# A change to a kernel

A Trainium2 kernel in raw Bass. Each change is traced through the code before it is run; then its result is given, and at the end why.

## The inputs

The reference program's inputs, by name, type and shape:

~~~text
x: float32 [8, 512, 512]
ctx_1024: float32 [8, 120, 512]
mask_Bx1xSxS2_ik1: int32 [8, 1, 512, 120]
L0_xattn_wq: float32 [512, 512]
L0_xattn_bq: float32 [512]
L0_xattn_wk: float32 [512, 512]
L0_xattn_bk: float32 [512]
L0_xattn_wv: float32 [512, 512]
L0_xattn_bv: float32 [512]
L0_xattn_wo: float32 [512, 512]
L0_xattn_bo: float32 [512]
L0_ffn_w1: float32 [2048, 512]
L0_ffn_b1: float32 [2048]
L0_ffn_w2: float32 [512, 2048]
L0_ffn_b2: float32 [512]
~~~

## The kernel

This version passes the check below. Parts that the changes do not touch are left out, as marked.

~~~python
from contextlib import ExitStack
import concourse.bass as bass
from concourse import mybir
ALU = mybir.AluOpType
ACT = mybir.ActivationFunctionType
F32 = mybir.dt.float32
F32R = mybir.dt.float32r
BF16 = mybir.dt.bfloat16
I32 = mybir.dt.int32
AX_X = mybir.AxisListType.X
P = 128
LN_EPS = 1e-5
RMS_EPS = 1e-5
QUANT_FLOOR = 1e-5
QMAX = 127.0
MASKED_SCORE = 1e-9
MAGIC = 12582912.0
def xattn_bitffn_kernel(nc, x, ctx_in, mask, wq, bq, wk, bk, wv, bv, wo, bo, w1, b1, w2, b2, out):
    NB, S, D = x.shape
    S2 = ctx_in.shape[1]
    F = w1.shape[0]
    HD = 32
    HG = P // HD
    G = D // P
    T = S // P
    KD = D // P
    KF = F // P
    U = G * T
    CH = 512
    FC = F // CH
    GK = HG * S2
    SCALE = float(HD) ** -0.5
    assert S == CH and D == CH and GK <= CH and T == G and FC == 4 and KF == 16
    with ExitStack() as stack:
        def sb(name, shape, dt=F32):
            return stack.enter_context(nc.sbuf_tensor(name, shape, dt))
        def psum(name, shape, dt=F32):
            return stack.enter_context(nc.psum_tensor(name, shape, dt))
        def sem(name):
            return stack.enter_context(nc.semaphore(name))
# ... lines 41 to 64 left out
        x2 = sb("x2", [P, T, D])
# ... lines 66 to 69 left out
        v_s = sb("v_s", [S2, D])
# ... lines 71 to 74 left out
        ctxT = prob[:, 2].rearrange("p (k c) -> p k c", k=KD)
        oT_h = sb("oT_h", [P, G, S], F32R)
        oT_l = sb("oT_l", [P, G, S], F32R)
        nmax = sb("nmax", [P, 4, HG])
        psums = sb("psums", [P, 4, HG])
        pinv = sb("pinv", [P, 4, HG])
        bn1 = sb("bn1", [P, T, 6])
        mv1 = sb("mv1", [P, T, 2])
        veps1 = sb("veps1", [P, T])
        rstd1 = sb("rstd1", [P, T])
        bn2 = sb("bn2", [P, T, 6])
        mv2 = sb("mv2", [P, T, 2])
        ln2 = sb("ln2", [P, 5, T])
        y = sb("y", [P, T, D])
        yq = sb("yq", [P, 4, T])
        y_deq = sb("y_deq", [P, T])
        q_x = sb("q_x", [P, T, D], BF16)
        q_xT = sb("q_xT", [P, KD, P], BF16)
        hs = sb("hs", [P, 7, T])
        h_deq = sb("h_deq", [P, T])
        q_h = sb("q_h", [P, F], BF16)
        q_hT = sb("q_hT", [P, KF, P], BF16)
        ones = q_hT[:, 0:2].rearrange("p k q -> p (k q)").bitcast(F32)
        ps_s = [psum(f"ps_s{i}", [P, CH]) for i in range(3)]
        ps_t = [psum(f"ps_t{i}", [P, CH]) for i in range(2)]
        ps_a = psum("ps_a", [P, CH])
        ps_f = [psum(f"ps_f{i}", [P, CH]) for i in range(2)]
        names = """wq_in wk_in wv_in wo_in piece0_in piece1_in wq_high wq_split wo_high wo_split bias_in bias_col_in x_loaded res_loaded ctx_loaded mask_loaded out0 out1
            consts_pool consts_dve waits_over bias_ready
            w_abs_done w_sum_full w_clipped w_magic wT_full wT_evac w_stats kblk_zero xT_low oT_low
            ln1_part ln1_stats ln1_veps ln1_rstd xn_ready xres_ready hidden_ready
            kv_full kv_evac pt_full pt_evac qo_full qo_evac
            sc_full sc_masked sc_max exp_done inv_ready prob_ready
            wo_full x2_ready ln2_part ln2_stats ln2_math
            y_ready y_abs y_scales y_magic qx_ready x2b2_ready
            f_full f_evac gelu_done sq_done h_abs h_rms h_scales h_magic qh_ready""".split()
        s = {n: sem(n) for n in names}
        per = dict(x_loaded=16, res_loaded=16, ctx_loaded=16, mask_loaded=16, out0=32, out1=32,
                   ln1_part=T, ln1_stats=T, ln1_veps=1, ln1_rstd=1, xn_ready=T, xres_ready=T, hidden_ready=1,
                   kv_full=3, kv_evac=3, pt_full=KD + U, pt_evac=KD + U, qo_full=2 * G, qo_evac=2 * G, xT_low=KD, oT_low=G,
                   sc_full=U, sc_masked=U, sc_max=U, exp_done=U, inv_ready=U, prob_ready=U,
                   wo_full=T, x2_ready=T, ln2_part=T, ln2_stats=T, ln2_math=6,
                   y_ready=T, y_abs=T, y_scales=6, y_magic=T, qx_ready=T, x2b2_ready=T,
                   f_full=8 * T, f_evac=8 * T, gelu_done=T, sq_done=T, h_abs=T, h_rms=2 * T, h_scales=4 * T,
                   h_magic=T, qh_ready=T)
        credit = dict(f_evac=2, qh_ready=2, out0=16, out1=16)
        def wait(eng, name, batch, k):
            v = batch * per[name] + (k + credit.get(name, 0))
            if not isinstance(v, int) or v > 0:
                eng.wait_ge(s[name], v)
        def wait_apart(eng, name, batch, k):
            v = batch * per[name] + (k + credit.get(name, 0))
            if isinstance(v, int):
                eng.wait_ge(s[name], v)
            else:
                eng.wait_ge(s[name], v).then_inc(s["waits_over"], 1)
        LAG = 3
        QO = [("q", 0), ("q", 1), ("q", 2), ("o", 0), ("q", 3), ("o", 1), ("o", 2), ("o", 3)]
        FU = []
# ... lines 134 to 141 left out
        WP = 4
# ... lines 143 to 146 left out
        def _(sp):
# ... lines 148 to 175 left out
            def prefetch(a):
                wait(sp, "pt_full", a, KD)
                sp.dma_start(xn[:], x_v[bass.ds(a + 1, 1)].rearrange("a p t d -> (a p) t d")
                             ).then_inc(s["x_loaded"], 16)
            def prefetch_ctx_and_mask(a):
                wait(sp, "sc_full", a, U)
                sp.dma_start(ctx_s, ctx_in[bass.ds(a + 1, 1)].rearrange("a k d -> (a k) d")
                             ).then_inc(s["ctx_loaded"], 16)
                wait(sp, "sc_masked", a, U)
                sp.dma_start(hidden_key[:], mask_v[bass.ds(a + 1, 1)].rearrange("a p t k -> (a p) t k")
                             ).then_inc(s["mask_loaded"], 16)
            def prefetch_residual(a):
                wait(sp, "x2b2_ready", a, T)
                sp.dma_start(x2[:], x_v[bass.ds(a + 1, 1)].rearrange("a p t d -> (a p) t d")
                             ).then_inc(s["res_loaded"], 16)
            def store(b):
                for t in range(T):
                    wait(sp, "f_evac", b, FU.index(("y", t, 0)) + 1)
                    sp.dma_start(out_v[bass.ds(b, 1), t].rearrange("a p d -> (a p) d"), y[:, t]
                                 ).then_inc(s[f"out{t % 2}"], 16)
            for n in range(2, 2 * WP):
                load_piece(n)
            prefetch(0)
            for n in range(2 * WP, 4 * WP):
                load_piece(n)
            prefetch_ctx_and_mask(0)
            with sp.Fori(0, NB - 2) as b:
                prefetch_residual(b)
                prefetch(b + 1)
                store(b)
                prefetch_ctx_and_mask(b + 1)
            prefetch_residual(NB - 2)
            store(NB - 2)
            store(NB - 1)
            wait(sp, "out0", NB - 1, per["out0"])
            wait(sp, "out1", NB - 1, per["out1"])
        @block.tensor
        def _(pe):
            def sum_weights():
                pe.wait_ge(s["w_abs_done"], 2 * WP)
                nc.tensor.matmul(ps_f[0][:, 0:2 * WP], ones, w_abs[:].rearrange("p m j -> p (m j)"),
                                 start=True, stop=True).then_inc(s["w_sum_full"], 1)
            def transpose_piece(n):
                m, j = divmod(n, WP)
# ... lines 220 to 231 left out
            def product3(bank, k, kinds, last_k):
                for i, (a, b) in enumerate(kinds):
                    last = nc.tensor.matmul(bank, a, b, start=(k == 0 and i == 0), stop=(last_k and i == 2))
                return last
            def f_bank(b, use):
                n = FU.index(use)
                wait(pe, "f_evac", b, n - 1)
                return ps_f[n % 2]
            def ffn_xT(b, t):
                wait(pe, "qx_ready", b, t + 1)
                bank = f_bank(b, ("xT", t, 0))[:].bitcast(BF16)
                for k in range(KD):
                    last = nc.tensor.transpose(bank[:, k * P:(k + 1) * P], q_x[:, t, k * P:(k + 1) * P], ident_b[:])
                last.then_inc(s["f_full"], 1)
            def ffn_up(b, t):
                wait(pe, "f_evac", b, FU.index(("xT", t, 0)) + 1)
                for c in range(FC):
                    bank = f_bank(b, ("z", t, c))
                    for k in range(KD):
                        last = nc.tensor.matmul(bank[:], q_xT[:, k], w1T[:, k, c * CH:(c + 1) * CH],
                                                start=(k == 0), stop=(k == KD - 1))
                    last.then_inc(s["f_full"], 1)
            def ffn_hT(b, t):
                wait(pe, "qh_ready", b, t + 1)
                for j in range(2):
                    bank = f_bank(b, ("hT", t, j))[:].bitcast(BF16)
                    for i in range(8):
                        f = 8 * j + i
                        last = nc.tensor.transpose(bank[:, i * P:(i + 1) * P], q_h[:, f * P:(f + 1) * P],
                                                   ident_b[:])
                    last.then_inc(s["f_full"], 1)
            def ffn_down(b, t):
                wait(pe, "f_evac", b, FU.index(("hT", t, 1)) + 1)
                bank = f_bank(b, ("y", t, 0))
                for f in range(KF):
                    last = nc.tensor.matmul(bank[:], q_hT[:, f], w2T[:, f], start=(f == 0), stop=(f == KF - 1))
                last.then_inc(s["f_full"], 1)
            def ffn_piece(b, u):
                t, piece = divmod(u, 4)
                if piece == 1:
                    ffn_xT(b, t)
                elif piece == 2:
                    ffn_up(b, t)
                    if t > 0:
                        ffn_hT(b, t - 1)
                elif piece == 3 and t > 0:
                    ffn_down(b, t - 1)
            def a_bank_free(a, n):
                wait(pe, "qo_evac", a, n)
                what, g = QO[n - 1]
                if what == "o":
                    wait(pe, "oT_low", a if n >= 1 else a - 1, g + 1)
            def project_q(a, g):
                n = QO.index(("q", g))
                a_bank_free(a, n)
                if g == 0:
                    wait(pe, "xT_low", a, KD)
                for k in range(KD):
                    wh, wl = wq_h[:, k, g * P:(g + 1) * P], wq_l[:, k, g * P:(g + 1) * P]
                    last = product3(ps_a[:], k, ((wh, xnT_h[:, k]), (wh, xnT_l[:, k]), (wl, xnT_h[:, k])),
                                    k == KD - 1)
                last.then_inc(s["qo_full"], 1)
            def transpose_xn(a, blocks):
                wait(pe, "xn_ready", a, T)
                for k in blocks:
# ... lines 297 to 299 left out
                    for t in range(T):
                        last = nc.tensor.transpose(ps_t[k % 2][:, t * P:(t + 1) * P], xn[:, t, k * P:(k + 1) * P],
                                                   ident[:])
                    last.then_inc(s["pt_full"], 1)
            def before_units(a, first):
                wait(pe, "ctx_loaded", a, 16)
                wait(pe, "x2_ready", a - 1, 2)
                for k in range(KD):
                    last = nc.tensor.transpose(ps_s[2][:, k * S2:(k + 1) * S2], ctx_s[:, k * P:(k + 1) * P],
                                               ident[0:S2, 0:S2])
                last.then_inc(s["kv_full"], 1)
                if first:
                    pe.wait_ge(s["wq_split"], 1)
                project_q(a, 0)
                wait(pe, "kv_evac", a, 1)
                wait(pe, "x2_ready", a - 1, T)
                if first:
                    pe.wait_ge(s["wk_in"], 16)
                    pe.wait_ge(s["wv_in"], 16)
                for g in range(G):
                    for k in range(KD):
                        last = nc.tensor.matmul(ps_s[0][:, g * S2:(g + 1) * S2], wk_s[:, k, g * P:(g + 1) * P],
                                                ctxT[:, k], start=(k == 0), stop=(k == KD - 1))
                last.then_inc(s["kv_full"], 1)
                for k in range(KD):
                    last = nc.tensor.matmul(ps_s[1][0:S2, :], ctxT[:, k], wv_s[:, k], start=(k == 0),
                                            stop=(k == KD - 1))
                last.then_inc(s["kv_full"], 1)
            def scores(a, u):
                g, t = divmod(u, T)
                if u < 2:
                    wait(pe, "kv_evac", a, u + 2)
                elif u >= 3:
                    wait(pe, "exp_done", a, u - 2)
                if t == 0:
                    wait(pe, "qo_evac", a, QO.index(("q", g)) + 1)
                nc.tensor.matmul(ps_s[u % 3][:, 0:GK], qT[:, g, t * P:(t + 1) * P], kblk[:, g],
                                 start=True, stop=True).then_inc(s["sc_full"], 1)
            def transpose_probs(a, u):
                n = KD + u
                wait(pe, "prob_ready", a, u + 1)
                wait(pe, "pt_evac", a, n - 1)
                if u < 2:
                    wait(pe, "xT_low", a, KD)
                for i in range(HG):
                    last = nc.tensor.transpose(ps_t[n % 2][0:S2, i * P:(i + 1) * P],
                                               prob[:, u % 4, i * S2:(i + 1) * S2], ident[:])
                last.then_inc(s["pt_full"], 1)
            def attend(a, g):
                n = QO.index(("o", g))
                a_bank_free(a, n)
                wait(pe, "pt_evac", a, KD + T * (g + 1))
                for i in range(HG):
                    h = g * HG + i
                    last = nc.tensor.matmul(ps_a[i * HD:(i + 1) * HD, :], v_s[:, h * HD:(h + 1) * HD],
                                            probT[0:S2, g % 2, i], start=True, stop=True)
                last.then_inc(s["qo_full"], 1)
# ... lines 357 to 371 left out
            def step(b, attention=True, ffn=True, first=False, more=True):
                a = b + 1
                if attention:
                    before_units(a, first)
                for u in range(U):
                    g, t = divmod(u, T)
                    if attention:
                        scores(a, u)
                    if ffn:
                        ffn_piece(b, u)
                    if first and u == U // 2:
                        sum_weights()
                    if first and u > U // 2:
                        transpose_piece(u - U // 2 - 1)
                    if attention:
                        if t == 0 and g + 1 < G:
                            project_q(a, g + 1)
                        if u >= LAG:
                            transpose_probs(a, u - LAG)
                        if t == 3 and g > 0:
                            attend(a, g - 1)
                if first:
                    transpose_piece(2 * WP - 1)
                if attention:
                    for u in range(U - LAG, U):
                        transpose_probs(a, u)
                    if more:
                        transpose_xn(a + 1, (0, 1))
                    attend(a, G - 1)
                    if more:
                        transpose_xn(a + 1, (2, 3))
                    project_out(a, (0, 1), first)
                if ffn:
                    ffn_hT(b, T - 1)
                    ffn_down(b, T - 1)
                if attention:
                    project_out(a, (2, 3), first)
# ... lines 409 to 417 left out
        def _(act):
            def evac_pt(a, n):
# ... lines 420 to 422 left out
                else:
                    g, t = divmod(n - KD, T)
                    nc.scalar.copy(probT[0:S2, g % 2, :, t * P:(t + 1) * P],
                                   ps_t[n % 2][0:S2, :].rearrange("p (h q) -> p h q", h=HG)
                                   ).then_inc(s["pt_evac"], 1)
            def evac_qo(a, what, g):
                n = QO.index((what, g))
                wait(act, "qo_full", a, n + 1)
                if what == "q":
                    nc.scalar.activation(qT[:, g], ps_a[:], ACT.Identity, bias=bq_col[:, g:g + 1],
                                         scale=SCALE).then_inc(s["qo_evac"], 1)
                else:
                    nc.scalar.activation(oT_h[:, g], ps_a[:], ACT.Identity, bias=bv_col[:, g:g + 1]
                                         ).then_inc(s["qo_evac"], 1)
            def exps(a, u):
                wait(act, "sc_max", a, u + 1)
                for i in range(HG):
                    last = nc.scalar.activation(prob[:, u % 4, i * S2:(i + 1) * S2],
                                                ps_s[u % 3][:, i * S2:(i + 1) * S2], ACT.Exp,
                                                bias=nmax[:, u % 4, i:i + 1], accum_out=psums[:, u % 4, i:i + 1])
                last.then_inc(s["exp_done"], 1)
            def gelu(b, t):
                wait(act, "f_evac", b, FU.index(("z", t, FC - 1)) + 1)
                nc.scalar.activation(hid[:, t % 2], hid[:, t % 2], ACT.Gelu).then_inc(s["gelu_done"], 1)
            def square_h(b, t):
                wait(act, "gelu_done", b, t + 1)
                if t > 0:
                    wait(act, "f_full", b, FU.index(("hT", t - 1, 1)) + 1)
# ... lines 451 to 459 left out
            def evac_piece(n):
                m, j = divmod(n, WP)
                for q in range(4):
                    i = 4 * n + q
                    act.wait_ge(s["wT_full"], i + 1)
                    if m == 0:
                        dst, src = w1T[:, q, j * CH:(j + 1) * CH], ps_f[i % 2][:]
                    else:
                        dst = w2T[:, 4 * q:4 * q + 4, j * P:(j + 1) * P]
                        src = ps_f[i % 2][:].rearrange("p (c d) -> p c d", c=4)
                    nc.scalar.activation(dst, src, ACT.Copy, bias=-MAGIC).then_inc(s["wT_evac"], 1)
            def step(b, attention=True, ffn=True, more=True, first=False):
                a = b + 1
                if attention:
                    evac_qo(a, "q", 0)
                for u in range(U):
                    g, t = divmod(u, T)
                    if attention:
                        exps(a, u)
                    if ffn and t == 0 and g > 0:
                        square_h(b, g - 1)
                    if ffn and t == 3:
                        gelu(b, g)
                    if first and u < U // 2:
                        sum_abs(u)
                    if first and u == U // 2:
                        act.wait_ge(s["wo_in"], 16)
                        nc.scalar.copy(wo_h[:], y[:]).then_inc(s["wo_high"], 1)
                    if first and u > U // 2:
                        evac_piece(u - U // 2 - 1)
                    if attention:
                        if t == 0 and g + 1 < G:
                            evac_qo(a, "q", g + 1)
                        if u >= LAG:
                            evac_pt(a, KD + u - LAG)
                        if t == 3 and g > 0:
                            evac_qo(a, "o", g - 1)
                if ffn:
                    square_h(b, T - 1)
                if first:
                    evac_piece(2 * WP - 1)
                if attention:
                    for u in range(U - LAG, U):
                        evac_pt(a, KD + u)
                    if more:
                        evac_pt(a + 1, 0)
                        evac_pt(a + 1, 1)
                    evac_qo(a, "o", G - 1)
                    if more:
                        evac_pt(a + 1, 2)
                        evac_pt(a + 1, 3)
# ... lines 511 to 521 left out
        def _(dve):
# ... lines 523 to 545 left out
            def oT_low(a, g):
                n = QO.index(("o", g))
                wait(dve, "qo_evac", a, n + 1)
                v.scalar_tensor_tensor(oT_l[:, g], ps_a[:], bv_col[:, g:g + 1], oT_h[:, g].bitcast(F32),
                                       ALU.add, ALU.subtract).then_inc(s["oT_low"], 1)
            def ln1_stats(a, t):
                if t == 0:
                    wait(dve, "x_loaded", a, 16)
                v.bn_stats(out=bn1[:, t], in_=xn[:, t]).then_inc(s["ln1_part"], 1)
                wait_apart(dve, "ln1_part", a, t + 1)
                v.bn_aggr(out=mv1[:, t], in_=bn1[:, t]).then_inc(s["ln1_stats"], 1)
            def ln1_apply(a, t):
                wait(dve, "ln1_rstd", a, 1)
                v.tensor_scalar(xn[:, t], xn[:, t], mv1[:, t, 0:1], rstd1[:, t:t + 1], ALU.subtract, ALU.mult
                                ).then_inc(s["xn_ready"], 1)
            def hide(a):
                wait(dve, "mask_loaded", a, 16)
                v.tensor_scalar(hidden_key[:], hidden_key[:], 0.0, None, ALU.is_equal).then_inc(s["hidden_ready"], 1)
            def evac_kv(a):
                wait(dve, "kv_full", a, 2)
                for i in range(HG):
                    r = slice(i * HD, (i + 1) * HD)
                    last = v.tensor_tensor(kblk[r, :, i], ps_s[0][r, 0:G * S2].rearrange("p (g c) -> p g c", g=G),
                                           bk_col[r].unsqueeze(2).to_broadcast([HD, G, S2]), ALU.add)
                last.then_inc(s["kv_evac"], 1)
                wait(dve, "kv_full", a, 3)
                v.tensor_copy(v_s[:], ps_s[1][0:S2, :]).then_inc(s["kv_evac"], 1)
            def evac_ctx(a):
                wait(dve, "kv_full", a, 1)
                v.tensor_copy(ctxT[:], ps_s[2][:, 0:KD * S2].rearrange("p (k c) -> p k c", k=KD)
                              ).then_inc(s["kv_evac"], 1)
            def softmax_max(a, u):
                g, t = divmod(u, T)
                sc = ps_s[u % 3][:, 0:GK].rearrange("p (h c) -> p h c", h=HG)
                if u == 0:
                    wait(dve, "hidden_ready", a, 1)
                wait_apart(dve, "sc_full", a, u + 1)
                v.copy_predicated(sc, hidden_key[:, t].unsqueeze(1).to_broadcast([P, HG, S2]),
                                  masked_c[:].unsqueeze(2).to_broadcast([P, HG, S2])).then_inc(s["sc_masked"], 1)
                wait(dve, "sc_masked", a, u + 1)
                v.tensor_reduce(out=nmax[:, u % 4], in_=sc, op=ALU.max, axis=AX_X, negate=True
                                ).then_inc(s["sc_max"], 1)
            def softmax_inv(a, u):
                wait(dve, "exp_done", a, u + 1)
                v.reciprocal(pinv[:, u % 4], psums[:, u % 4]).then_inc(s["inv_ready"], 1)
            def residual(a, t):
                wait(dve, "wo_full", a, t + 1)
                wait(dve, "xres_ready", a, t + 1)
                v.tensor_tensor(x2[:, t], ps_s[(t + 1) % 3][:], x2[:, t], ALU.add).then_inc(s["x2_ready"], 1)
                wait(dve, "x2_ready", a, t + 1)
                v.bn_stats(out=bn2[:, t], in_=x2[:, t]).then_inc(s["ln2_part"], 1)
                wait_apart(dve, "ln2_part", a, t + 1)
                v.bn_aggr(out=mv2[:, t], in_=bn2[:, t]).then_inc(s["ln2_stats"], 1)
            def ln2_apply(b):
                wait(dve, "ln2_math", b, 2)
                wait(dve, "out0", b, 0)
                wait(dve, "out1", b, 0)
                for t in range(T):
                    v.tensor_scalar(y[:, t], x2[:, t], mv2[:, t, 0:1], ln2[:, 1, t:t + 1], ALU.subtract, ALU.mult
                                    ).then_inc(s["y_ready"], 1)
                for t in range(T):
                    wait(dve, "y_ready", b, t + 1)
                    v.tensor_reduce(out=yq[:, 0, t:t + 1], in_=y[:, t], op=ALU.max, axis=AX_X,
                                    apply_absolute_value=True).then_inc(s["y_abs"], 1)
            def x_scales(b):
                wait(dve, "y_abs", b, T)
                wait(dve, "ln2_math", b, 6)
                v.tensor_tensor(yq[:, 1], yq[:, 0], ln2[:, 4], ALU.mult).then_inc(s["y_scales"], 1)
                wait(dve, "y_scales", b, 1)
                v.tensor_scalar(yq[:, 1], yq[:, 1], QUANT_FLOOR, None, ALU.max).then_inc(s["y_scales"], 1)
                wait(dve, "y_scales", b, 2)
                v.reciprocal(yq[:, 2], yq[:, 1]).then_inc(s["y_scales"], 1)
                v.tensor_scalar(y_deq[:], yq[:, 1], w_deq[:, 0:1], None, ALU.mult).then_inc(s["y_scales"], 1)
                wait(dve, "y_scales", b, 4)
                v.tensor_tensor(yq[:, 3], yq[:, 2], ln2[:, 4], ALU.mult).then_inc(s["y_scales"], 1)
                wait(dve, "y_scales", b, 5)
                v.tensor_scalar(yq[:, 3], yq[:, 3], QMAX, None, ALU.mult).then_inc(s["y_scales"], 1)
            def quantize_x(b, tiles):
                wait(dve, "y_scales", b, 6)
                for t in tiles:
                    v.tensor_scalar(y[:, t], y[:, t], yq[:, 3, t:t + 1], MAGIC, ALU.mult, ALU.add
                                    ).then_inc(s["y_magic"], 1)
# ... lines 628 to 631 left out
            def evac_xT(b, t):
                bank = f_bank(b, ("xT", t, 0))[:].bitcast(BF16)
                v.tensor_copy(q_xT[:], bank[:, 0:KD * P].rearrange("p (k q) -> p k q", k=KD)
                              ).then_inc(s["f_evac"], 1)
            def evac_up(b, t):
                wait(dve, "qh_ready", b, t - 1)
                for c in range(FC):
                    bank = f_bank(b, ("z", t, c))
                    v.scalar_tensor_tensor(hid[:, t % 2, c * CH:(c + 1) * CH], bank[:], y_deq[:, t:t + 1],
                                           b1_row[:, c * CH:(c + 1) * CH], ALU.mult, ALU.add
                                           ).then_inc(s["f_evac"], 1)
            def abs_h(b, t):
                wait(dve, "gelu_done", b, t + 1)
                v.tensor_reduce(out=hs[:, 3, t:t + 1], in_=hid[:, t % 2], op=ALU.max, axis=AX_X,
                                apply_absolute_value=True).then_inc(s["h_abs"], 1)
            def quantize_h(b, t):
                wait(dve, "h_abs", b, t + 1)
                wait(dve, "h_rms", b, 2 * t + 2)
                v.tensor_scalar(hs[:, 4, t:t + 1], hs[:, 3, t:t + 1], hs[:, 2, t:t + 1], QUANT_FLOOR, ALU.mult, ALU.max
                                ).then_inc(s["h_scales"], 1)
                wait(dve, "h_scales", b, 4 * t + 1)
                v.reciprocal(hs[:, 5, t:t + 1], hs[:, 4, t:t + 1]).then_inc(s["h_scales"], 1)
                v.tensor_scalar(h_deq[:, t:t + 1], hs[:, 4, t:t + 1], w_deq[:, 1:2], None, ALU.mult
                                ).then_inc(s["h_scales"], 1)
                wait(dve, "h_scales", b, 4 * t + 3)
                v.tensor_scalar(hs[:, 6, t:t + 1], hs[:, 5, t:t + 1], hs[:, 2, t:t + 1], QMAX, ALU.mult, ALU.mult
                                ).then_inc(s["h_scales"], 1)
                wait(dve, "h_scales", b, 4 * t + 4)
                wait(dve, "sq_done", b, t + 1)
                v.tensor_scalar(hid[:, t % 2], hid[:, t % 2], hs[:, 6, t:t + 1], MAGIC, ALU.mult, ALU.add
                                ).then_inc(s["h_magic"], 1)
            def evac_hT(b, t):
                for j in range(2):
                    bank = f_bank(b, ("hT", t, j))[:].bitcast(BF16)
                    v.tensor_copy(q_hT[:, 8 * j:8 * j + 8], bank.rearrange("p (k q) -> p k q", k=8)
                                  ).then_inc(s["f_evac"], 1)
            def evac_down(b, t):
                bank = f_bank(b, ("y", t, 0))
                wait(dve, "x2b2_ready", b, t + 1)
                v.scalar_tensor_tensor(y[:, t], bank[:], h_deq[:, t:t + 1], y[:, t], ALU.mult, ALU.add
                                       ).then_inc(s["f_evac"], 1)
            def ffn_piece(b, u):
                t, piece = divmod(u, 4)
                if piece == 0 and t > 0:
                    abs_h(b, t - 1)
                elif piece == 1:
                    if t > 0:
                        quantize_h(b, t - 1)
                    evac_xT(b, t)
                elif piece == 2:
                    evac_up(b, t)
                    if t > 0:
                        evac_hT(b, t - 1)
                elif piece == 3 and t > 0:
                    evac_down(b, t - 1)
            def step(b, attention=True, ffn=True, next_ln=True, first=False):
                a = b + 1
                if attention:
                    hide(a)
                    evac_ctx(a)
                if ffn:
                    ln2_apply(b)
                if attention:
                    evac_kv(a)
                if ffn:
                    x_scales(b)
                    quantize_x(b, (0,))
                for u in range(U):
                    if attention:
                        softmax_max(a, u)
                        if u >= 1:
                            softmax_inv(a, u - 1)
                        if next_ln and 8 <= u < 12:
                            ln1_stats(a + 1, u - 8)
                        if next_ln and 12 <= u < 16:
                            ln1_apply(a + 1, u - 12)
                    if ffn and u == 0:
                        quantize_x(b, range(1, T))
                    if ffn:
                        ffn_piece(b, u)
                    if attention and u % T == 3 and u > T:
                        oT_low(a, u // T - 1)
                    if first and u == U // 2:
                        dve.wait_ge(s["wo_high"], 1)
                        v.tensor_tensor(wo_l[:], y[:], wo_h[:].bitcast(F32), ALU.subtract).then_inc(s["wo_split"], 1)
                        weight_scales()
                    if first and u >= U // 2:
                        quantize_piece(u - U // 2)
                if attention:
                    softmax_inv(a, U - 1)
                if ffn:
                    abs_h(b, T - 1)
                    quantize_h(b, T - 1)
                if attention:
                    if next_ln:
                        xT_low(a + 1, 0)
                        xT_low(a + 1, 1)
                    oT_low(a, G - 1)
                    if next_ln:
                        xT_low(a + 1, 2)
                        xT_low(a + 1, 3)
                    residual(a, 0)
                    residual(a, 1)
                if ffn:
                    evac_hT(b, T - 1)
                    evac_down(b, T - 1)
                if attention:
                    residual(a, 2)
                    residual(a, 3)
            v.memset(ones, 1.0).then_inc(s["consts_dve"], 1)
            v.memset(masked_c[:], MASKED_SCORE).then_inc(s["f_evac"], credit["f_evac"])
            v.memset(nmax[:], 0.0).then_inc(s["out0"], credit["out0"])
            v.memset(pinv[:], 0.0).then_inc(s["out1"], credit["out1"])
            v.memset(kblk[:], 0.0).then_inc(s["kblk_zero"], 1)
            for t in range(T):
                ln1_stats(0, t)
            for t in range(T):
                ln1_apply(0, t)
            for k in range(KD):
                xT_low(0, k)
            dve.wait_ge(s["bias_col_in"], 48)
            v.tensor_scalar(bq_col[:], bq_col[:], SCALE, None, ALU.mult).then_inc(s["bias_ready"], 1)
            dve.wait_ge(s["wq_high"], 1)
            v.tensor_tensor(wq_l[:], y[:], wq_h[:].bitcast(F32), ALU.subtract).then_inc(s["wq_split"], 1)
            dve.wait_ge(s["kblk_zero"], 1)
            step(-1, ffn=False, first=True)
# ... lines 758 to 763 left out
        def _(pool):
            gp = nc.gpsimd
            def ln1_math(a):
                wait_apart(pool, "ln1_stats", a, T)
                gp.tensor_scalar(veps1[:], mv1[:, :, 1], LN_EPS, 1.0, ALU.add, ALU.mult).then_inc(s["ln1_veps"], 1)
                wait(pool, "ln1_veps", a, 1)
                gp.tensor_tensor(rstd1[:], veps1[:], neg_half[:], ALU.pow).then_inc(s["ln1_rstd"], 1)
            def add_bo(a, t):
                wait(pool, "res_loaded", a, 16)
                gp.tensor_tensor(x2[:, t], x2[:, t], bo_row[:], ALU.add).then_inc(s["xres_ready"], 1)
            def ln2_math(b):
                wait_apart(pool, "ln2_stats", b, T)
                gp.tensor_scalar(ln2[:, 0], mv2[:, :, 1], LN_EPS, 1.0, ALU.add, ALU.mult).then_inc(s["ln2_math"], 1)
                wait(pool, "ln2_math", b, 1)
                gp.tensor_tensor(ln2[:, 1], ln2[:, 0], neg_half[:], ALU.pow).then_inc(s["ln2_math"], 1)
                wait(pool, "ln2_math", b, 2)
                gp.tensor_tensor(ln2[:, 2], mv2[:, :, 1], ln2[:, 1], ALU.mult).then_inc(s["ln2_math"], 1)
                wait(pool, "ln2_math", b, 3)
                gp.tensor_tensor(ln2[:, 3], ln2[:, 2], ln2[:, 1], ALU.mult).then_inc(s["ln2_math"], 1)
                wait_apart(pool, "ln2_math", b, 4)
                gp.tensor_scalar(ln2[:, 3], ln2[:, 3], RMS_EPS, 1.0, ALU.add, ALU.mult).then_inc(s["ln2_math"], 1)
                wait(pool, "ln2_math", b, 5)
                gp.tensor_tensor(ln2[:, 4], ln2[:, 3], neg_half[:], ALU.pow).then_inc(s["ln2_math"], 1)
            def round_x(b, t):
                wait_apart(pool, "y_magic", b, t + 1)
                gp.tensor_scalar(q_x[:, t], y[:, t], 1.0, -MAGIC, ALU.mult, ALU.add).then_inc(s["qx_ready"], 1)
            def add_b2(b, t):
                wait(pool, "qx_ready", b, t + 1)
                gp.tensor_tensor(y[:, t], x2[:, t], b2_row[:], ALU.add).then_inc(s["x2b2_ready"], 1)
            def normalize(a, u):
                wait(pool, "inv_ready", a, u + 1)
                pr = prob[:, u % 4].rearrange("p (h c) -> p h c", h=HG)
                gp.tensor_tensor(pr, pr, pinv[:, u % 4].unsqueeze(2).to_broadcast([P, HG, S2]), ALU.mult
                                 ).then_inc(s["prob_ready"], 1)
            def rms_h(b, t):
                wait_apart(pool, "sq_done", b, t + 1)
                gp.tensor_scalar(hs[:, 1, t:t + 1], hs[:, 0, t:t + 1], 1.0 / F, RMS_EPS, ALU.mult, ALU.add
                                 ).then_inc(s["h_rms"], 1)
                wait(pool, "h_rms", b, 2 * t + 1)
                gp.tensor_tensor(hs[:, 2, t:t + 1], hs[:, 1, t:t + 1], neg_half[:, 0:1], ALU.pow
                                 ).then_inc(s["h_rms"], 1)
            def round_h(b, t):
                wait_apart(pool, "h_magic", b, t + 1)
                gp.tensor_scalar(q_h[:], hid[:, t % 2], 1.0, -MAGIC, ALU.mult, ALU.add
                                 ).then_inc(s["qh_ready"], 1)
            def step(b, attention=True, ffn=True, next_ln=True):
                a = b + 1
                if ffn:
                    ln2_math(b)
                    for t in range(T):
                        round_x(b, t)
                for u in range(1, U + 2):
                    if attention and u <= U:
                        normalize(a, u - 1)
                    if ffn and u <= T:
                        add_b2(b, u - 1)
                    if attention and 11 <= u < 11 + T:
                        add_bo(a, u - 11)
                    if attention and next_ln and u == 12:
                        ln1_math(a + 1)
                    if ffn and u % 4 == 1 and u > 1:
                        rms_h(b, u // 4 - 1)
                        round_h(b, u // 4 - 1)
            gp.memset(ident[:], 0.0).then_inc(s["consts_pool"], 1)
            pool.wait_ge(s["consts_pool"], 1)
            gp.affine_select(out=ident[:], in_=ident[:], compare_op=ALU.not_equal, fill=1.0, base=0,
                             pattern=[[-1, P]], channel_multiplier=1).then_inc(s["consts_pool"], 1)
            pool.wait_ge(s["consts_pool"], 2)
            gp.tensor_copy(ident_b[:], ident[:]).then_inc(s["consts_pool"], 1)
            gp.memset(neg_half[:], -0.5).then_inc(s["consts_pool"], 1)
            gp.memset(hs[:, 6], 0.0).then_inc(s["qh_ready"], credit["qh_ready"])
            pool.wait_ge(s["consts_pool"], 4)
            ln1_math(0)
            pool.wait_ge(s["bias_in"], 48)
            step(-1, ffn=False)
            with pool.Fori(0, NB - 2) as b:
# ... lines 840 to 842 left out
_INS = ['x', 'ctx_1024', 'mask_Bx1xSxS2_ik1', 'L0_xattn_wq', 'L0_xattn_bq', 'L0_xattn_wk', 'L0_xattn_bk',
        'L0_xattn_wv', 'L0_xattn_bv', 'L0_xattn_wo', 'L0_xattn_bo', 'L0_ffn_w1', 'L0_ffn_b1', 'L0_ffn_w2', 'L0_ffn_b2']
_OUTS = [((8, 512, 512), 'float32')]
def kernel(**inputs):
# ... lines 847 to 852 left out
    for name in _INS:
        a = _np.ascontiguousarray(inputs[name])
        arrays[f"in_{name}_dram"] = a
        args.append(nc.dram_tensor(f"in_{name}_dram", a.shape, _mybir.dt.from_np(a.dtype), kind="ExternalInput").ap())
    for i, (shape, dtype) in enumerate(_OUTS):
        dt = _mybir.dt.from_np(_np.dtype(dtype))
        args.append(nc.dram_tensor(f"out_{i}_dram", shape, dt, kind="ExternalOutput").ap())
# ... lines 860 to 863 left out
~~~

## The check

Each version is built for the chip and then run in the instruction-level simulator with its race detector on. The run must end, and the outputs must be finite and agree with the reference within bounds. A version can fail by a data race, a semaphore race, a deadlock, NaN or inf, wrong values, a read of memory that it has not written, or a refusal by the build. The simulator fills memory that was never written with NaN and refuses most reads of bytes that still belong to an earlier tile.

## Change 1, to the kernel above

~~~diff
--- before.py
+++ after.py
@@ -84,7 +84,7 @@
         rstd1 = sb("rstd1", [P, T])
         bn2 = sb("bn2", [P, T, 6])
         mv2 = sb("mv2", [P, T, 2])
-        ln2 = sb("ln2", [P, 5, T])
+        ln2 = sb("ln2", [P, 6, T])
         y = sb("y", [P, T, D])
         yq = sb("yq", [P, 4, T])
         y_deq = sb("y_deq", [P, T])
@@ -103,7 +103,7 @@
             consts_pool consts_dve waits_over bias_ready
             w_abs_done w_sum_full w_clipped w_magic wT_full wT_evac w_stats kblk_zero xT_low oT_low
             ln1_part ln1_stats ln1_veps ln1_rstd xn_ready xres_ready hidden_ready
-            kv_full kv_evac pt_full pt_evac qo_full qo_evac
+            kv_full ctx_evac k_evac v_evac pt_full pt_evac qo_full qo_evac
             sc_full sc_masked sc_max exp_done inv_ready prob_ready
             wo_full x2_ready ln2_part ln2_stats ln2_math
             y_ready y_abs y_scales y_magic qx_ready x2b2_ready
@@ -111,9 +111,9 @@
         s = {n: sem(n) for n in names}
         per = dict(x_loaded=16, res_loaded=16, ctx_loaded=16, mask_loaded=16, out0=32, out1=32,
                    ln1_part=T, ln1_stats=T, ln1_veps=1, ln1_rstd=1, xn_ready=T, xres_ready=T, hidden_ready=1,
-                   kv_full=3, kv_evac=3, pt_full=KD + U, pt_evac=KD + U, qo_full=2 * G, qo_evac=2 * G, xT_low=KD, oT_low=G,
+                   kv_full=3, ctx_evac=1, k_evac=1, v_evac=1, pt_full=KD + U, pt_evac=KD + U, qo_full=2 * G, qo_evac=2 * G, xT_low=KD, oT_low=G,
                    sc_full=U, sc_masked=U, sc_max=U, exp_done=U, inv_ready=U, prob_ready=U,
-                   wo_full=T, x2_ready=T, ln2_part=T, ln2_stats=T, ln2_math=6,
+                   wo_full=T, x2_ready=T, ln2_part=T, ln2_stats=T, ln2_math=7,
                    y_ready=T, y_abs=T, y_scales=6, y_magic=T, qx_ready=T, x2b2_ready=T,
                    f_full=8 * T, f_evac=8 * T, gelu_done=T, sq_done=T, h_abs=T, h_rms=2 * T, h_scales=4 * T,
                    h_magic=T, qh_ready=T)
@@ -188,8 +188,8 @@
                 wait(sp, "x2b2_ready", a, T)
                 sp.dma_start(x2[:], x_v[bass.ds(a + 1, 1)].rearrange("a p t d -> (a p) t d")
                              ).then_inc(s["res_loaded"], 16)
-            def store(b):
-                for t in range(T):
+            def store(b, tiles):
+                for t in tiles:
                     wait(sp, "f_evac", b, FU.index(("y", t, 0)) + 1)
                     sp.dma_start(out_v[bass.ds(b, 1), t].rearrange("a p d -> (a p) d"), y[:, t]
                                  ).then_inc(s[f"out{t % 2}"], 16)
@@ -202,11 +202,12 @@
             with sp.Fori(0, NB - 2) as b:
                 prefetch_residual(b)
                 prefetch(b + 1)
-                store(b)
+                store(b, range(T - 1))
                 prefetch_ctx_and_mask(b + 1)
+                store(b, (T - 1,))
             prefetch_residual(NB - 2)
-            store(NB - 2)
-            store(NB - 1)
+            store(NB - 2, range(T))
+            store(NB - 1, range(T))
             wait(sp, "out0", NB - 1, per["out0"])
             wait(sp, "out1", NB - 1, per["out1"])
         @block.tensor
@@ -272,10 +273,10 @@
                     ffn_xT(b, t)
                 elif piece == 2:
                     ffn_up(b, t)
-                    if t > 0:
-                        ffn_hT(b, t - 1)
                 elif piece == 3 and t > 0:
-                    ffn_down(b, t - 1)
+                    ffn_hT(b, t - 1)
+                elif piece == 0 and t > 1:
+                    ffn_down(b, t - 2)
             def a_bank_free(a, n):
                 wait(pe, "qo_evac", a, n)
                 what, g = QO[n - 1]
@@ -311,7 +312,7 @@
                 if first:
                     pe.wait_ge(s["wq_split"], 1)
                 project_q(a, 0)
-                wait(pe, "kv_evac", a, 1)
+                wait(pe, "ctx_evac", a, 1)
                 wait(pe, "x2_ready", a - 1, T)
                 if first:
                     pe.wait_ge(s["wk_in"], 16)
@@ -327,8 +328,10 @@
                 last.then_inc(s["kv_full"], 1)
             def scores(a, u):
                 g, t = divmod(u, T)
-                if u < 2:
-                    wait(pe, "kv_evac", a, u + 2)
+                if u == 0:
+                    wait(pe, "k_evac", a, 1)
+                elif u == 1:
+                    wait(pe, "v_evac", a, 1)
                 elif u >= 3:
                     wait(pe, "exp_done", a, u - 2)
                 if t == 0:
@@ -392,6 +395,8 @@
                             attend(a, g - 1)
                 if first:
                     transpose_piece(2 * WP - 1)
+                if ffn:
+                    ffn_down(b, T - 2)
                 if attention:
                     for u in range(U - LAG, U):
                         transpose_probs(a, u)
@@ -434,6 +439,13 @@
                 else:
                     nc.scalar.activation(oT_h[:, g], ps_a[:], ACT.Identity, bias=bv_col[:, g:g + 1]
                                          ).then_inc(s["qo_evac"], 1)
+            def evac_ctx(a):
+                wait(act, "kv_full", a, 1)
+                nc.scalar.copy(ctxT, ps_s[2][:, 0:KD * S2].rearrange("p (k c) -> p k c", k=KD)
+                               ).then_inc(s["ctx_evac"], 1)
+            def evac_v(a):
+                wait(act, "kv_full", a, 3)
+                nc.scalar.copy(v_s[:], ps_s[1][0:S2, :]).then_inc(s["v_evac"], 1)
             def exps(a, u):
                 wait(act, "sc_max", a, u + 1)
                 for i in range(HG):
@@ -471,7 +483,9 @@
             def step(b, attention=True, ffn=True, more=True, first=False):
                 a = b + 1
                 if attention:
+                    evac_ctx(a)
                     evac_qo(a, "q", 0)
+                    evac_v(a)
                 for u in range(U):
                     g, t = divmod(u, T)
                     if attention:
@@ -561,19 +575,13 @@
             def hide(a):
                 wait(dve, "mask_loaded", a, 16)
                 v.tensor_scalar(hidden_key[:], hidden_key[:], 0.0, None, ALU.is_equal).then_inc(s["hidden_ready"], 1)
-            def evac_kv(a):
+            def evac_k(a):
                 wait(dve, "kv_full", a, 2)
                 for i in range(HG):
                     r = slice(i * HD, (i + 1) * HD)
                     last = v.tensor_tensor(kblk[r, :, i], ps_s[0][r, 0:G * S2].rearrange("p (g c) -> p g c", g=G),
                                            bk_col[r].unsqueeze(2).to_broadcast([HD, G, S2]), ALU.add)
-                last.then_inc(s["kv_evac"], 1)
-                wait(dve, "kv_full", a, 3)
-                v.tensor_copy(v_s[:], ps_s[1][0:S2, :]).then_inc(s["kv_evac"], 1)
-            def evac_ctx(a):
-                wait(dve, "kv_full", a, 1)
-                v.tensor_copy(ctxT[:], ps_s[2][:, 0:KD * S2].rearrange("p (k c) -> p k c", k=KD)
-                              ).then_inc(s["kv_evac"], 1)
+                last.then_inc(s["k_evac"], 1)
             def softmax_max(a, u):
                 g, t = divmod(u, T)
                 sc = ps_s[u % 3][:, 0:GK].rearrange("p (h c) -> p h c", h=HG)
@@ -596,28 +604,23 @@
                 v.bn_stats(out=bn2[:, t], in_=x2[:, t]).then_inc(s["ln2_part"], 1)
                 wait_apart(dve, "ln2_part", a, t + 1)
                 v.bn_aggr(out=mv2[:, t], in_=bn2[:, t]).then_inc(s["ln2_stats"], 1)
-            def ln2_apply(b):
-                wait(dve, "ln2_math", b, 2)
-                wait(dve, "out0", b, 0)
-                wait(dve, "out1", b, 0)
-                for t in range(T):
-                    v.tensor_scalar(y[:, t], x2[:, t], mv2[:, t, 0:1], ln2[:, 1, t:t + 1], ALU.subtract, ALU.mult
-                                    ).then_inc(s["y_ready"], 1)
-                for t in range(T):
-                    wait(dve, "y_ready", b, t + 1)
-                    v.tensor_reduce(out=yq[:, 0, t:t + 1], in_=y[:, t], op=ALU.max, axis=AX_X,
-                                    apply_absolute_value=True).then_inc(s["y_abs"], 1)
+                wait(dve, f"out{t % 2}", a - 1, 16 * (t // 2 + 1))
+                wait_apart(dve, "ln2_stats", a, t + 1)
+                v.tensor_scalar(y[:, t], x2[:, t], mv2[:, t, 0:1], None, ALU.subtract).then_inc(s["y_ready"], 1)
+                wait(dve, "y_ready", a, t + 1)
+                v.tensor_reduce(out=yq[:, 0, t:t + 1], in_=y[:, t], op=ALU.max, axis=AX_X,
+                                apply_absolute_value=True).then_inc(s["y_abs"], 1)
             def x_scales(b):
                 wait(dve, "y_abs", b, T)
-                wait(dve, "ln2_math", b, 6)
-                v.tensor_tensor(yq[:, 1], yq[:, 0], ln2[:, 4], ALU.mult).then_inc(s["y_scales"], 1)
+                wait(dve, "ln2_math", b, 7)
+                v.tensor_tensor(yq[:, 1], yq[:, 0], ln2[:, 5], ALU.mult).then_inc(s["y_scales"], 1)
                 wait(dve, "y_scales", b, 1)
                 v.tensor_scalar(yq[:, 1], yq[:, 1], QUANT_FLOOR, None, ALU.max).then_inc(s["y_scales"], 1)
                 wait(dve, "y_scales", b, 2)
                 v.reciprocal(yq[:, 2], yq[:, 1]).then_inc(s["y_scales"], 1)
                 v.tensor_scalar(y_deq[:], yq[:, 1], w_deq[:, 0:1], None, ALU.mult).then_inc(s["y_scales"], 1)
                 wait(dve, "y_scales", b, 4)
-                v.tensor_tensor(yq[:, 3], yq[:, 2], ln2[:, 4], ALU.mult).then_inc(s["y_scales"], 1)
+                v.tensor_tensor(yq[:, 3], yq[:, 2], ln2[:, 5], ALU.mult).then_inc(s["y_scales"], 1)
                 wait(dve, "y_scales", b, 5)
                 v.tensor_scalar(yq[:, 3], yq[:, 3], QMAX, None, ALU.mult).then_inc(s["y_scales"], 1)
             def quantize_x(b, tiles):
@@ -674,43 +677,41 @@
                 t, piece = divmod(u, 4)
                 if piece == 0 and t > 0:
                     abs_h(b, t - 1)
+                    if t > 1:
+                        evac_down(b, t - 2)
                 elif piece == 1:
+                    evac_xT(b, t)
                     if t > 0:
                         quantize_h(b, t - 1)
-                    evac_xT(b, t)
                 elif piece == 2:
                     evac_up(b, t)
-                    if t > 0:
-                        evac_hT(b, t - 1)
                 elif piece == 3 and t > 0:
-                    evac_down(b, t - 1)
+                    evac_hT(b, t - 1)
             def step(b, attention=True, ffn=True, next_ln=True, first=False):
                 a = b + 1
                 if attention:
                     hide(a)
-                    evac_ctx(a)
-                if ffn:
-                    ln2_apply(b)
-                if attention:
-                    evac_kv(a)
                 if ffn:
                     x_scales(b)
+                if attention:
+                    evac_k(a)
+                if ffn:
                     quantize_x(b, (0,))
                 for u in range(U):
                     if attention:
                         softmax_max(a, u)
                         if u >= 1:
                             softmax_inv(a, u - 1)
-                        if next_ln and 8 <= u < 12:
-                            ln1_stats(a + 1, u - 8)
-                        if next_ln and 12 <= u < 16:
-                            ln1_apply(a + 1, u - 12)
                     if ffn and u == 0:
                         quantize_x(b, range(1, T))
                     if ffn:
                         ffn_piece(b, u)
                     if attention and u % T == 3 and u > T:
                         oT_low(a, u // T - 1)
+                    if next_ln and 8 <= u < 12:
+                        ln1_stats(a + 1, u - 8)
+                    if next_ln and 12 <= u < 16:
+                        ln1_apply(a + 1, u - 12)
                     if first and u == U // 2:
                         dve.wait_ge(s["wo_high"], 1)
                         v.tensor_tensor(wo_l[:], y[:], wo_h[:].bitcast(F32), ALU.subtract).then_inc(s["wo_split"], 1)
@@ -720,6 +721,7 @@
                 if attention:
                     softmax_inv(a, U - 1)
                 if ffn:
+                    evac_down(b, T - 2)
                     abs_h(b, T - 1)
                     quantize_h(b, T - 1)
                 if attention:
@@ -784,6 +786,8 @@
                 gp.tensor_scalar(ln2[:, 3], ln2[:, 3], RMS_EPS, 1.0, ALU.add, ALU.mult).then_inc(s["ln2_math"], 1)
                 wait(pool, "ln2_math", b, 5)
                 gp.tensor_tensor(ln2[:, 4], ln2[:, 3], neg_half[:], ALU.pow).then_inc(s["ln2_math"], 1)
+                wait(pool, "ln2_math", b, 6)
+                gp.tensor_tensor(ln2[:, 5], ln2[:, 4], ln2[:, 1], ALU.mult).then_inc(s["ln2_math"], 1)
             def round_x(b, t):
                 wait_apart(pool, "y_magic", b, t + 1)
                 gp.tensor_scalar(q_x[:, t], y[:, t], 1.0, -MAGIC, ALU.mult, ALU.add).then_inc(s["qx_ready"], 1)
@@ -813,17 +817,18 @@
                     for t in range(T):
                         round_x(b, t)
                 for u in range(1, U + 2):
+                    if ffn and u % 4 == 0:
+                        rms_h(b, u // 4 - 1)
+                    if attention and next_ln and u == 12:
+                        ln1_math(a + 1)
                     if attention and u <= U:
                         normalize(a, u - 1)
                     if ffn and u <= T:
                         add_b2(b, u - 1)
-                    if attention and 11 <= u < 11 + T:
-                        add_bo(a, u - 11)
-                    if attention and next_ln and u == 12:
-                        ln1_math(a + 1)
                     if ffn and u % 4 == 1 and u > 1:
-                        rms_h(b, u // 4 - 1)
                         round_h(b, u // 4 - 1)
+                    if attention and 13 <= u < 13 + T:
+                        add_bo(a, u - 13)
             gp.memset(ident[:], 0.0).then_inc(s["consts_pool"], 1)
             pool.wait_ge(s["consts_pool"], 1)
             gp.affine_select(out=ident[:], in_=ident[:], compare_op=ALU.not_equal, fill=1.0, base=0,
~~~

### Trace

**Step 1. Hunks in order.**
- `ln2` grows from 5 to 6 rows (16 bytes per partition); `ln2_math` counts 7 per batch.
- `kv_evac` splits into `ctx_evac`, `k_evac` and `v_evac`, one each per batch.
- SP: `store(b, tiles)`; tile 3 is stored after `prefetch_ctx_and_mask(b + 1)`.
- PE: `ffn_hT(t-1)` moves to piece 3, `ffn_down(t-2)` to piece 0, `ffn_down(T-2)` after the loop; `scores` waits on the new names.
- ACT: takes `evac_ctx` (ps_s[2] to ctxT) and `evac_v` (ps_s[1] to v_s).
- DVE: `evac_k` only; `ln2_apply` is gone; `residual` writes `y` and `yq[:, 0]` and waits per tile on `out0`/`out1`; the FFN pieces are reordered; the `ln1_*` calls leave the `if attention:` block.
- Pool: new row `ln2[:, 5]`; `rms_h`, `ln1_math` and `add_bo` move.

**Step 2. Does the arithmetic still agree?** `y` now holds x2 minus the mean, without rstd. Row 5 is `ln2[:, 4] * ln2[:, 1]`, so max|y| times row 5 equals the old max times row 4, and `yq[:, 3]` carries the same factor. Row 5 is written under `ln2_math` 7, which `x_scales` awaits; its inputs are awaited at 6. GpSimd touches SBUF only. Values agree.

**Step 3. Do the K, V and context evacuations keep their order?** ACT waits `kv_full` 1, copies ps_s[2], and PE waits `ctx_evac` 1 before reading ctxT. ACT then does q0 and waits `kv_full` 3. PE issues these in the same order, so there is no cycle. `scores(0)` waits `k_evac` before rewriting ps_s[0]; `scores(1)` waits `v_evac` before rewriting ps_s[1]; ps_s[2] was released by the ctx_evac wait. ctxT lives in `prob[:, 2]`: `exps(2)` follows sc_max 3, hence scores(2), hence the V matmuls, since the Trainium skill's tensor engine page says matmuls complete in program order. `attend` reads v_s behind the v_evac wait. ScalarE may read PSUM. Closed.

**Step 4. Does the bank order FU still hold?** The FU lines and `f_bank` are left out. Old PE order: xT0, z0, xT1, z1, hT0, y0, xT2, z2, hT1, y1, xT3, z3, hT2, y2, hT3, y3. New: u=7 hT0, u=8 y0, u=9 xT2, u=10 z2, u=11 hT1, u=12 y1, u=13 xT3, u=14 z3, u=15 hT2, after the loop y2, then hT3, y3. The sequence is the same. DVE evacuates in that same sequence (u=7 hT0, u=8 y0, u=9 xT2), so indices match. q_hT is overwritten by evac_hT(t) only after evac_down(t-1), which needed the matmuls that read it.

**Step 5. Is there a cycle with the moved Pool work?** At Pool u=4t, `rms_h(t-1)` waits `sq_done`, raised by ACT at u=4t after exps(4t). That needs scores(4t), which needs exp_done 4t-2 and probabilities up to 4t-4, already normalized by Pool at u=4t-3. DVE's `quantize_h(t-1)` at u=4t+1 awaits that rms_h. At Pool u=12, ln1_math needs ln1_stats from DVE u=8..11; ln1_apply follows at DVE u=12. No cycle. add_bo at u=13..16 precedes residual.

**Step 6. Does `next_ln` outside `if attention:` hang?** In a final FFN-only step with next_ln left True, `ln1_stats(NB + 1, 0)` would await an x load that SP never issues. The DVE calls after step(-1) are left out, so whether that step passes next_ln=False is unknown; this stays a conditional risk.

**Step 7. Is `y` free when residual writes it?** In step -1, y serves wo staging; the wo_l subtraction reads it at u=8 on DVE, before residual(0). ACT's wo_h copy is covered by the `wo_high` wait. Whether load_piece or quantize_piece also uses y is not visible. In step b, the readers of y tiles are the stores, which leads to the waits.

**Step 8. What does the new per-tile store wait prove?** The line is `wait(dve, f"out{t % 2}", a - 1, 16 * (t // 2 + 1))`. With per=32 and credit=16, a=1 (b=0): residual(1,0) waits out0 >= 0+16+16 = 32, residual(1,2) waits out0 >= 48; the out1 waits match. Before the batch out0 is 16 from the memset. Store of tile 0 adds 16, store of tile 2 adds 16. So 32 is meant to mean "tile 0 has landed".

Can tile 2's store be in flight at that wait? SP issues tile 2 after f_evac for y2. DVE runs `evac_down(b, T - 2)`, that is y2, just after the loop, before residual(1,0). SP's `store(b, range(T - 1))` covers tiles 0, 1, 2 with no wait on out0 between them. So both DMAs may be outstanding when DVE reaches its wait.

Does any line order tile 0's completion before tile 2's issue? SP waits only f_evac, and DVE waits out0 nowhere else in the step now that ln2_apply is gone. Nothing does. The Trainium skill's DMA page says a DMA's 16 increments come from engines that finish independently, and that two DMAs in flight sharing a semaphore let a threshold pass on the later one's increments. Here 15 of tile 0 plus 1 of tile 2 gives 32 with tile 0 still being read, after which DVE overwrites `y[:, 0]`.

**Step 9. Was this present before?** The removed waits were `wait(dve, "out0", b, 0)` and its twin: the total over all stores of the previous batch, with no further store issued until DVE proceeded. Only the full count released them, so the sharing was harmless. The new intermediate count removes that.

out1 behaves likewise for tile 1: residual(1,1) waits out1 >= 32 while tile 3's store comes only after evac_down(b,3), later on DVE, so tile 3 cannot interfere. The waits for tiles 2 and 3 are at full totals. Only the tile 0 wait is exposed.

**Step 10. Can the tile 3 store block?** residual(1,3) waits out1 48. SP reaches that store after sc_full and sc_masked of a=1, both finished by then, and after f_evac y3, earlier on DVE. No hang.

**Step 11. Weighing.** Numerics, bank order, evacuations and Pool order close. The printed fault is the out0 wait at 32b+32, which tile 0 and tile 2 increments can meet together, with the overwrite of `y[:, 0]` behind it. In time tile 0's store probably finishes long before, so values may come out right, but no semaphore orders the two. It arises in the first loop iteration, ahead of the conditional hang of step 6. Forecast: a semaphore race on out0.

Verdict before the run: it fails with a semaphore race (chance of passing: 22 in 100).

### Result

The version failed with a semaphore race.

~~~text
SemaphoreRace: DVE (I-3771) waits for semaphore $116 out0 >= 32, which can be met by SP (I-141) (incremented it to 32) and also by SP (I-157) (incremented it to 48): on hardware the wait may pass after either.
~~~

## Trying a fix

Step 8 found it: I-3771 is the `out0` wait before the write of `y[:, 0]`; its 32 can be filled by I-141, tile 0, or I-157, tile 2. The repair must await 48, where both stores count. Step 6's likely stray `ln1_stats` call is guarded too.

~~~diff
--- before.py
+++ after.py
@@ -605,5 +605,5 @@
                 wait_apart(dve, "ln2_part", a, t + 1)
                 v.bn_aggr(out=mv2[:, t], in_=bn2[:, t]).then_inc(s["ln2_stats"], 1)
-                wait(dve, f"out{t % 2}", a - 1, 16 * (t // 2 + 1))
+                wait(dve, f"out{t % 2}", a - 1, 16 if t == 1 else 32)
                 wait_apart(dve, "ln2_stats", a, t + 1)
                 v.tensor_scalar(y[:, t], x2[:, t], mv2[:, t, 0:1], None, ALU.subtract).then_inc(s["y_ready"], 1)
@@ -709,7 +709,7 @@
                     if attention and u % T == 3 and u > T:
                         oT_low(a, u // T - 1)
-                    if next_ln and 8 <= u < 12:
+                    if attention and next_ln and 8 <= u < 12:
                         ln1_stats(a + 1, u - 8)
-                    if next_ln and 12 <= u < 16:
+                    if attention and next_ln and 12 <= u < 16:
                         ln1_apply(a + 1, u - 12)
                     if first and u == U // 2:
~~~

For a=1 the tile 0 wait becomes 48, reached only when both stores on `out0` have landed. Tile 2's store follows `evac_down(b, T - 2)`, earlier on DVE, so no cycle arises. Tile 1 keeps 32 on `out1`: tile 3's store comes after that wait. The guard restores the old condition for `ln1`. The remaining risk is a fault in left-out lines, such as another user of `y` in step -1. Chance of passing: 85 in 100.

The patched version passed the check.

The run confirms that the race on `out0` is gone; the patched version was not run on a chip. The patch cures it but adds order: `residual(a, 0)` now waits for tile 2's store too, giving up that overlap. "The repair must await 48" is too strong: a semaphore of tile 0's own would also do. The `ln1` guards guess at left-out calls, and no run tested them alone.

## Why change 1 failed

The DMA skill page gives the rule: a DMA's 16 increments come from engines that finish independently, so while two stores in flight share a semaphore, a partial count proves neither landed. Before the change, `ln2_apply` asked for the whole total of the previous batch, and no later store could issue before DVE passed it.

On hardware the output could be wrong: DVE could overwrite `y[:, 0]` while its store still reads it (not run).

The trace in hindsight. The forecast was right. Step 8 decided it.

Step 8 also says "DVE waits out0 nowhere else in the step". False: `residual(1,2)` waits `out0` >= 48 in that step, but later, so the finding stands.

Step 5 says that `sq_done` is raised "by ACT at u=4t after exps(4t)". That holds for t = 1 to 3. The `rms_h(3)` at Pool u=16 awaits `square_h(b, T - 1)`, which ACT runs after its loop; that needs no Pool work from u=16 on, so there is still no cycle.

Step 7 says that in step b "the readers of y tiles are the stores". Pool's `round_x` and DVE's `quantize_x` and `evac_down` read them too. They are ordered: `evac_down(b, t)` precedes `residual(a, t)` on DVE and waits `x2b2_ready`, which follows `qx_ready`, and this covers `round_x` and `quantize_x`; `evac_down` itself is covered through the store, which waits for its `f_evac` and is awaited on `out0` or `out1` in `residual(a, t)`.

Step 4 says "The FU lines and `f_bank` are left out". PE's `f_bank` is printed; DVE's is not.

Steps 4, 6 and 7 rest partly on left-out lines. The first result settles the `out0` wait, not step 6's conditional hang. The patched version rules that hang out with its `attention` guards, so its pass does not show whether the failing version had it.

To carry over. When a wait for all of a batch's stores becomes a wait per tile, check whether a later store on the same semaphore can be in flight at that wait with nothing ordering the earlier store's completion before the later one's issue; if so, an intermediate count does not prove the earlier store landed.
